# A change to a kernel

A Trainium2 kernel in raw Bass. Each change is traced through the code before it is run; then its result is given, and at the end why.

## The inputs

From the reference program:

~~~python
kernel_name = 'mk_conv_attn_hybrid_d2_conv_nchw256_r4_57004c'
~~~

The reference program's inputs, by name, type and shape:

~~~text
x: float32 [8, 64, 56, 56]
L0_conv_weight: float32 [64, 576]
L1_attn_Wq: float32 [64, 64]
L1_attn_bq: float32 [64]
L1_attn_Wk: float32 [64, 64]
L1_attn_bk: float32 [64]
L1_attn_Wv: float32 [64, 64]
L1_attn_bv: float32 [64]
L1_ffn_gate_w: float32 [64, 16]
L1_ffn_gate_b: float32 [16]
L1_ffn_w1: float32 [16, 64, 128]
L1_ffn_w2: float32 [16, 64, 128]
L1_ffn_w3: float32 [16, 128, 64]
~~~

## The kernel

This version passes the check below. Parts that the changes do not touch are left out, as marked.

~~~python
import concourse.bass as bass
from concourse import mybir
from contextlib import ExitStack
f32 = mybir.dt.float32
f32r = mybir.dt.float32r
i32 = mybir.dt.int32
u32 = mybir.dt.uint32
ALU = mybir.AluOpType
ACT = mybir.ActivationFunctionType
AX = mybir.AxisListType
BATCHES, CHANNELS, SIDE = 8, 64, 56
TOKENS = SIDE * SIDE
ROWS = 8
CHUNK = ROWS * SIDE
CHUNKS = TOKENS // CHUNK
ALL = BATCHES * CHUNKS
TILE = 112
PER = CHUNK // TILE
TILES = TOKENS // TILE
PAD = SIDE + 2
TAPS = 9
KERNEL = 3
EXPERTS, HIDDEN, TOP = 16, 128, 2
SLOTS = 128
SORTED_MOST = TOP * TOKENS // SLOTS + EXPERTS - 1
SLICE = -(-SORTED_MOST // CHUNKS)
# ... lines 27 to 31 left out
def most_tiles(chunks):
    return -(-TOP * chunks * CHUNK // SLOTS) + EXPERTS - 1
class Group:
    def __init__(self, image, first, chunks, tile, size):
        self.image, self.first, self.chunks, self.tile, self.size = image, first, chunks, tile, size
        self.end = CHUNKS * image + first + chunks
        self.pairs = -(-most_tiles(chunks) // 2)
        self.slices = [min(size, self.pairs - k) for k in range(0, self.pairs, size)]
        self.part = slice(first * PER, (first + chunks) * PER)
        self.tiles = chunks * PER
        self.routed_at, self.room = self.end, tile + 2 * self.pairs
LONE_PAIRS = 4
GROUPS = [Group(image, 0, CHUNKS, 0, PAIRS) for image in range(BATCHES - 1)]
GROUPS.append(Group(BATCHES - 1, 0, FIRST_PART, 0, LONE_PAIRS))
GROUPS.append(Group(BATCHES - 1, FIRST_PART, CHUNKS - FIRST_PART, 2 * GROUPS[-1].pairs, LONE_PAIRS))
GROUP_SLICES = [(g, k, pairs) for g, group in enumerate(GROUPS) for k, pairs in enumerate(group.slices)]
SLICES = len(GROUP_SLICES)
SLICES_BEFORE = [sum(len(group.slices) for group in GROUPS[:g]) for g in range(len(GROUPS) + 1)]
LONE, DOUBLE = SLICES_BEFORE[BATCHES - 1], SLICES_BEFORE[BATCHES - 2]
SORTED_ROOM = [max(group.tile + 2 * group.pairs for group in GROUPS if group.image % 2 == p) for p in range(2)]
assert SORTED_MOST == most_tiles(CHUNKS)
def group_of(m):
    return next(g for g, group in enumerate(GROUPS) if m < group.end)
def fx_buffer(e):
    return (e - DOUBLE) % 2 if e >= DOUBLE else 0
# ... lines 57 to 71 stand in the diff
TURN = LONE + LAG["experts"]
EXPERTS_END = SLICES + LAG["experts"]
CODES_AT = {CHUNKS * (g + 1) + 3: g for g in range(BATCHES - 1)}
CODES_AT.update({GROUPS[-2].routed_at + 1: BATCHES - 1, TURN: BATCHES})
SCATTERS_LAST = {GROUPS[-2].routed_at + 1: (0, 1), GROUPS[-2].routed_at + 2: (2, 3), ALL: (4, 5, 6)}
LAST = LATE + 2 * CHUNKS - 1
STEPS = [(0, "pre", "normed"), (1, "pre", "conv"), (2, "pre", "convolved"), (3, "pre", "tokens"),
         (4, "post", "attended"), (4, "post", "residual"), (6, "post", "norm2a"), (7, "post", "norm2b"), (8, "post", "apply2"),
         (9, "stats", "stats"), (10, "post", "turned2"), (10, "pre", "norm1a"), (11, "post", "gate"), (11, "pre", "norm1b"),
         (12, "post", "logits"), (13, "stats", "mean"), (13, "stats", "deviation"), (14, "stats", "variance"), (14, "stats", "scale"),
         (14, "pre", "apply1"), (15, "post", "picked"), (16, "pre", "turned"), (16, "post", "compared"), (16, "post", "gate_exp"),
         (17, "post", "gates")]
EXPERT_STEPS = sorted(
# ... lines 85 to 94 left out
KEY_TILES = -(-TOKENS // 128)
COMBINE_AT_LAST, COMBINED_AT_LAST = (KEY_TILES, KEY_TILES + 3), (KEY_TILES + 2, KEY_TILES + 5)
GIVING = TILES - KEY_TILES
# ... lines 98 to 100 left out
LAST_GROUP = KEY_TILES // GROUP * GROUP - GROUP
assert 0 < GIVING < PER and FILLED <= KEY_TILES - OWN
WIDE = 128
FULL = CHUNK // WIDE
# ... lines 105 to 109 left out
def early(n):
    return (4, 1, 5, 1, 5, 1, 5)[n % CHUNKS] if 2 <= n < ALL else 0
def maximum_of(n, m):
    if n == 0:
        return divmod(m, FULL + 1)
    many = FULL * (CHUNKS - 1)
    if m < many or passes(n) == BOTH:
        return m // FULL, m % FULL
    return (m - many, FULL) if m < many + CHUNKS - 1 else (CHUNKS - 1, m - many - CHUNKS + 1)
def queries_of(n, j):
    c = n % CHUNKS
    first = c % QUERIES * CHUNK + j * WIDE + (CHUNK - FULL * WIDE) * (c % 2)
    return slice(first, first + (CHUNK - FULL * WIDE if c == CHUNKS - 1 and j == FULL else WIDE))
def wait_apart(engine, sem, value):
    engine.wait_ge(sem, value)
    engine.nop(nofuse=True)
def moved(count, parity):
    return (count + 1 - parity) // 2 * ROWS_MOVED
# ... lines 128 to 134 left out
class At:
    def __init__(self, u, c):
        self.u, self.c, self.static = u, c, isinstance(c, int)
        self.n = CHUNKS * u + c
        self.attends = 0 <= u < BATCHES
        self.beside = self.n < ALL
        self.ahead = self.attends and not (u == BATCHES - 1 and self.static and c == CHUNKS - 1)
        self.asks = self.attends and self.n + 2 < ALL
        self.routes = next((g for g, group in enumerate(GROUPS) if group.routed_at == self.n), None)
        self.ask_at = ASK_AT
        self.max_to = MAX_TO_FEW if passes(self.n + 1) == BOTH else MAX_TO
        self.next_u = u + 1 if self.static and c == CHUNKS - 1 else u
        self.next_c = 0 if self.static and c == CHUNKS - 1 else c + 1
    def index(self, stage):
        return min(max(self.n - LAG[stage], 0), SLICES if stage == "experts" else ALL)
    def active(self, stage):
        if stage == "stats":
            return 0 <= self.u + 2 < BATCHES
# ... lines 153 to 173 stand in the diff
        return COMBINED_AT_LAST[place] if self.n == ALL else COMBINED_AT[place]
# ... lines 175 to 183 stand in the diff
        if self.n >= EXPERTS_END:
            return []
        ends = self.n in (TURN - 1, EXPERTS_END - 1)
        first = self.n if self.n in (ALL, TURN) else self.n - 1
        return [At(*divmod(n, CHUNKS)) for n in range(first, self.n + ends) if ALL <= n < EXPERTS_END]
    def combined_before(self):
        return sum(len(At(*divmod(n, CHUNKS)).combines()) for n in range(self.n))
    def batch(self, stage):
        return GROUPS[self.group()].image if stage == "experts" else (self.n - LAG[stage]) // CHUNKS
# ... lines 193 to 198 left out
    def pairs_before(self):
        return sum(pairs for _, _, pairs in GROUP_SLICES[:self.index("experts")])
    def chunk(self, stage):
        if stage == "experts":
            return GROUP_SLICES[self.index("experts")][1]
        return self.index(stage) - CHUNKS * self.batch(stage)
def alone_pairs(at):
    bodies = range(ALL, TURN) if at.n < TURN else range(TURN, EXPERTS_END)
    return [(mine, pair) for mine in (At(*divmod(n, CHUNKS)) for n in bodies) for pair in range(mine.pair_count())]
def expert_steps(at):
    if at.beside:
        return [(i, name, at, pair) for i, _, name, pair in EXPERT_STEPS
                if at.active("experts") and pair < at.pair_count()]
    if not at.active("experts"):
        return []
    steps, pairs = [], alone_pairs(at)
    here = [k for k, (mine, _) in enumerate(pairs) if mine.n == at.n]
    if here[-1] == len(pairs) - 1:
        here += [len(pairs) + k for k in range(3)]
    for place, k in enumerate(here):
        for name, behind in (("fx", 0), ("hidden", 1), ("gated", 1), ("down", 3), ("turn", 2)):
            if 0 <= k - behind < len(pairs):
                steps.append((at.steps() - KEY_TILES + 1 + 4 * place, name) + pairs[k - behind])
    return steps
def iterations(body):
    for n in range(LAST + 1):
        body(At(*divmod(n, CHUNKS)))
FIRST = At(-2, CHUNKS - 1)
LEADS = [At(-1, c) for c in range(CHUNKS)]
ZEROS_AT = (1, 2, 3, 4)
ZEROS = [(p, c) for p in range(2) for c in range(-(-SORTED_ROOM[p] // SLICE))]
def build(nc, x, conv_w, wq, bq, wk, bk, wv, bv, gate_w, gate_b, w1, w2, w3, out):
    def scratch(name, shape):
        return nc.dram_tensor(name, shape, f32, kind="Internal").ap()
    sorted_x = [scratch(f"sorted_x{p}", (SORTED_ROOM[p] * SLOTS, 2 * CHANNELS)) for p in range(2)]
    sorted_y = [scratch(f"sorted_y{p}", (SORTED_ROOM[p] * SLOTS, CHANNELS)) for p in range(2)]
    kept = scratch("kept", (ALL, TILE, PER * CHANNELS))
# ... lines 236 to 238 left out
    with ctx:
        def sb(name, shape, dt=f32):
            return ctx.enter_context(nc.sbuf_tensor(name, shape, dt))
        def pb(name, shape, dt=f32):
            return ctx.enter_context(nc.psum_tensor(name, shape, dt))
        ident = sb("ident", [128, 128])
        pair_mean = sb("pair_mean", [128, 128])
        before = sb("before", [TILE, TILE])
# ... lines 247 to 252 left out
        not_first = {n: sb(f"not_first{n}", [TILE, EXPERTS * n]) for n in sorted({group.tiles for group in GROUPS})}
# ... lines 254 to 262 left out
        w12 = [sb(f"w12_{part}", [128, EXPERTS, 2 * HIDDEN], f32r) for part in ("hi", "lo")]
# ... lines 264 to 269 left out
        gn_mean, gn_d, gn_q, gn_e, gn_var, gn_rstd, gn_bias = [
            sb(f"gn_{n}", [128, 1]) for n in ("mean", "d", "q", "e", "var", "rstd", "bias")]
# ... lines 272 to 282 left out
        k_a = [sb(f"k_a{p}", [128, KEY_TILES * 128], f32r) for p in range(2)]
        v_s = [sb(f"v_s{p}", [128, KEY_TILES, CHANNELS]) for p in range(2)]
        v_give = sb("v_give", [TILE, GIVING, CHANNELS])
        q_a = sb("q_a", [128, QUERIES, CHUNK], f32r)
        q_b = sb("q_b", [128, QUERIES_LOW, CHUNK], f32r)
        prob = [sb(f"prob{i}", [128, CHUNK]) for i in range(PROBS)]
        max_part = [sb(f"max_part{p}", [WIDE, FULL + 1, CHUNKS]) for p in range(2)]
        max_neg = sb("max_neg", [WIDE, 2 * FULL + 1])
# ... lines 291 to 297 stand in the diff
        top8_i = sb("top8_i", [TILE, PER, 8], u32)
        top_f = sb("top_f", [TILE, PER, TOP])
        pick1 = sb("pick1", [TILE, EXPERTS, TILES])
        pick2 = sb("pick2", [TILE, EXPERTS, TILES])
        gates = sb("gates", [TILE, 4, 2, TILES])
        gate_d = sb("gate_d", [TILE, PER])
        gate_e = sb("gate_e", [TILE, PER])
        picks = sb("picks", [TILE, EXPERTS, TILES])
        in_tile = sb("in_tile", [TILE, EXPERTS, TILES])
        upto = sb("upto", [TILE, EXPERTS, TILES])
# ... lines 308 to 316 left out
        slot_f = sb("slot_f", [TILE, TOP, TILES])
        slot = sb("slot", [TILE, 4, TOP, TILES], u32)
# ... lines 319 to 329 left out
        got = [[sb(f"got{p}_{m}", [TILE, PER, CHANNELS]) for m in range(TOP)] for p in range(2)]
# ... lines 331 to 337 left out
        ps_y = pb("ps_y", [128, 512])
        ps_z = pb("ps_z", [128, 512])
        started = ctx.enter_context(nc.semaphore("started"))
        names = """weights_in w12_in w_twice wt_done wt_ready aug_link aug_ready qk_prod_done qk_hi_ready qk_ready consts pool_chain
# ... lines 342 to 345 left out
            qa_ready max_done max_red maxneg_ready shiftT_done shift_ready s_done p_ready pv_done
# ... lines 347 to 356 left out
        def tiles(c):
            return bass.ds(c * PER, PER)
# ... lines 359 to 362 left out
        def keys_of(p, c):
# ... lines 364 to 367 left out
            return [(0, own, k[:, KEY_TILES - OWN:KEY_TILES, 0:TILE]), (own, CHUNK, k[:, 0:FILLED, TILE:128])]
# ... lines 369 to 377 left out
        def _(sp):
# ... lines 379 to 405 left out
            def load_slice(at, part):
# ... lines 407 to 414 left out
                if part == 0:
                    for parity in range(2):
                        wait_apart(sp, s[f"scattered{parity}"], moved(GROUPS[nxt.group()].end, parity))
                if e > DOUBLE:
                    wait_apart(sp, s["s_done"], ONE + (BATCHES - 1) * CHUNKS * KEY_TILES)
# ... lines 420 to 423 left out
                sp.dma_start(fx_of[fx_buffer(e)][:, 2 * first:2 * last, :, :],
                             sorted_x[b % 2][bass.ds((nxt.slice_tile() + 2 * first) * SLOTS, 2 * (last - first) * SLOTS)]
                             .rearrange("(t p) (a c) -> p t a c", p=SLOTS, a=2))\
                    .then_inc(s[("fx_a_in", "fx_b_in", "fx2_a_in", "fx2_b_in")[2 * fx_buffer(e) + part]], 16)
# ... lines 428 to 440 left out
            def give(at):
                wait_apart(sp, s["xn_ready"], ONE + at.index("pre") + 1)
# ... lines 443 to 445 left out
            def store_experts(at):
                for mine in at.stores():
                    e, b, many = mine.index("experts"), mine.batch("experts"), 2 * mine.pair_count()
# ... lines 449 to 452 left out
                    sp.dma_start(sorted_y[b % 2][bass.ds(mine.slice_tile() * SLOTS, many * SLOTS)]
                                 .rearrange("(t p) c -> p t c", p=SLOTS), fy[e % 2][:, 0:many, :]).then_inc(s[f"fy_out{e % 2}"], 16)
# ... lines 455 to 457 left out
            def body(at, following=None):
# ... lines 459 to 497 left out
                if at.attends:
# ... lines 499 to 504 left out
            for at, nxt in zip(LEADS, LEADS[1:] + [At(0, 0)]):
                after = At(*divmod(nxt.n + 1, CHUNKS))
                load_halo(after.u + 1, after.c, at.index("pre") + 2)
# ... lines 508 to 510 left out
            for n in range(LAST + 1):
                at, nxt = [At(*divmod(m, CHUNKS)) for m in (n, n + 2)]
                body(at, (nxt.u + 1, nxt.c) if nxt.u + 1 < BATCHES else None)
            sp.wait_ge(s["stored"], ONE + 16 * ALL)
        @block.gpsimd
        def _(pool):
# ... lines 517 to 523 left out
            chain(g.memset(ident[:], 0.0))
            chain(g.affine_select(out=ident[:], in_=ident[:], compare_op=ALU.not_equal, fill=1.0, base=0,
# ... lines 526 to 546 left out
            for many, starts in not_first.items():
                chain(g.memset(starts[:], 1.0))
                chain(g.memset(starts[:].rearrange("p (e t) -> p e t", t=many)[:, :, 0:1], 0.0))
            chain(g.memset(xg[:], 0.0))
            for p in range(2):
                chain(g.memset(v_s[p][96:128, :, :], 0.0))
                chain(g.memset(v_s[p][0:TILE, :, 0:1], 1.0))
                chain(g.memset(key_tiles(p)[:, FILLED:KEY_TILES, TILE:128].bitcast(f32), 0.0))
# ... lines 555 to 564 left out
            def zero(p, c):
                many = min(SLICE, SORTED_ROOM[p] - c * SLICE)
                for half in range(2):
                    g.dma_start(sorted_x[p][c * SLICE * SLOTS:(c * SLICE + many) * SLOTS, half * CHANNELS:(half + 1) * CHANNELS]
                                .rearrange("(t p) c -> p t c", p=SLOTS), fy[0][:, 0:many, :])\
                        .then_inc(s["zeroed"], 16)
            def scatter(m, j):
                b, c = divmod(m, CHUNKS)
                if j == 0:
                    scatter_waits(m, b)
# ... lines 575 to 581 stand in the diff
                    wait_apart(pool, s[f"scattered{m % 2}"], m // 2 * ROWS_MOVED)
                wait_apart(pool, s["r_xn_ready"], ONE + m + 1)
                if b >= 2:
                    wait_apart(pool, s["fx_a_in"], ONE + (b - 1) * CHUNKS * 16)
                    wait_apart(pool, s["fx_b_in"], ONE + (b - 1) * (CHUNKS - 1) * 16)
            def gather(k, j):
                b, c = divmod(k, CHUNKS)
                if j == 0:
                    gather_waits(k, b)
                tile = c * PER + j
                for m in range(TOP):
                    g.indirect_dma_start(
                        out=got[k % 2][m][:, j, :], out_offset=None, in_=sorted_y[b % 2][0:GROUPS[group_of(k)].room * SLOTS],
                        in_offset=bass.IndirectOffsetOnAxis(ap=slot[:, b % 4, m, tile:tile + 1], axis=0)).then_inc(s[f"gathered{k % 2}"], 16)
# ... lines 596 to 601 left out
            def norm1(at):
                wait_apart(pool, s["ln_link"], ONE + (at.index("pre") + 1) * 6)
                g.tensor_tensor(ln_s[:, 3, :], ln_s[:, 2, :], minus_half[0:TILE, :], ALU.pow).then_inc(s["ln_rstd"], 1)
            def norm2(at):
                wait_apart(pool, s["ln2_link"], ONE + (at.index("post") + 1) * 6)
                g.tensor_tensor(ln2_s[:, 3, :], ln2_s[:, 2, :], minus_half[0:TILE, :], ALU.pow).then_inc(s["r_rstd"], 1)
            def group_rstd(b):
                wait_apart(pool, s["gn_var_ready"], ONE + b + 1)
                g.tensor_tensor(gn_rstd[:], gn_var[:], minus_half[:, 0:1], ALU.pow).then_inc(s["gn_rstd_ready"], 1)
# ... lines 611 to 636 stand in the diff
            group_rstd(1)
            iterations(body)
        @block.scalar
        def _(act):
            a = nc.scalar
            act.wait_ge(started, 1)
            def normed(at):
                n = at.index("pre")
                act.wait_ge(s["gn_scale_ready"], ONE + at.batch("pre") + 1)
# ... lines 646 to 653 left out
            def tokens(at):
                n = at.index("pre")
# ... lines 656 to 658 left out
                a.activation(tok[:, tokens_of(n), :].rearrange("p (h j) c -> p h j c", h=2),
                             ps_y[0:TILE, 0:PER * CHANNELS].rearrange("p (j h c) -> p h j c", j=2, h=2), ACT.Copy)\
                    .then_inc(s["tok_ready"], 1)
            def turned(at):
                n = at.index("pre")
                act.wait_ge(s["xt_done"], ONE + n + 1)
                for first, last, to in keys_of(at.batch("pre") % 2, at.c):
                    done = a.activation(to, ps_y[:, first:last].rearrange("p (t k) -> p t k", k=to.shape[2]), ACT.Copy)
                done.then_inc(s["k_ready"], 1)
            def turned2(at):
                r = at.index("post")
                act.wait_ge(s["r_t_done"], ONE + r + 1)
                act.wait_ge(s["logit_done"], ONE + r)
                a.activation(xn2T[:], ps_y[:, 0:CHUNK], ACT.Copy).then_inc(s["r_t_ready"], 1)
            def gate_exp(at):
                r = at.index("post")
# ... lines 675 to 677 left out
            def combined(k):
                act.wait_ge(s["c_t_done"], ONE + k + 1)
                act.wait_ge(s["stored"], ONE + k * 16)
                a.activation(out_s[:], ps_y[0:CHANNELS, 0:CHUNK], ACT.Copy).then_inc(s["out_ready"], 1)
                if k >= LATE_CHUNK:
                    wait_apart(act, s["out_ready"], ONE + k + 1)
                    act.dma_start(out_v[k // CHUNKS, :, cols(k % CHUNKS)], out_s[:]).then_inc(s["stored"], 16)
                    if k + 2 < ALL:
# ... lines 686 to 688 left out
            def expert(at, name, pair):
# ... lines 690 to 694 left out
                elif name == "hidden":
# ... lines 696 to 699 left out
                elif name == "turn":
# ... lines 701 to 703 left out
                elif name == "down":
# ... lines 705 to 710 left out
            events = {"normed": normed, "tokens": tokens, "turned": turned,
# ... lines 712 to 720 left out
            def body(at):
                experts = expert_steps(at)
                for i in range(at.steps()):
                    if at.attends:
                        act.wait_ge(s["s_done"], ONE + at.n * KEY_TILES + (i + 1))
                        a.activation(prob[(at.n * KEY_TILES + i) % PROBS][:], ps_s[(at.n * KEY_TILES + i) % 2][:, 0:CHUNK], ACT.Exp).then_inc(s["p_ready"], 1)
                    if i == Z_AFTER and at.active("post"):
                        act.wait_ge(s["pv_done"], ONE + (at.index("post") + 1) * KEY_TILES)
                        act.wait_ge(s["outp_done"], ONE + at.index("post"))
# ... lines 730 to 756 left out
        def _(dve):
# ... lines 758 to 761 left out
            def expert_weights(pair):
                dve.wait_ge(s["w12_in"], ONE + (pair + 1) * 4 * 16)
                for m, raw in enumerate((th, up)):
                    hi, lo = [part[:, bass.ds(pair * 2, 2), m * HIDDEN:(m + 1) * HIDDEN] for part in w12]
                    v.tensor_copy(hi, raw[:]).then_inc(s["w12_link"], 1)
# ... lines 767 to 779 left out
            def stats(at):
# ... lines 781 to 800 left out
            def scale(b):
                link = Link(dve, s["gn_link"], b * 4 + 3)
                dve.wait_ge(s["gn_var_done"], ONE + b + 1)
                v.tensor_scalar(gn_var[:], ps_y[:, 1:2], GN_EPS, None, ALU.add).then_inc(s["gn_var_ready"], 1)
# ... lines 805 to 807 left out
            def border(at):
                n = at.index("pre")
# ... lines 810 to 813 left out
            def conv(at):
                n = at.index("pre")
# ... lines 816 to 819 left out
            def norm1a(at):
                n = at.index("pre")
                dve.wait_ge(s["tok_ready"], ONE + n + 1)
                centre(Link(dve, s["ln_link"], n * 6), tok[:, tokens_of(n), :], ln_c, ln_s)
            def norm1b(at):
                spread(Link(dve, s["ln_link"], at.index("pre") * 6 + 3), ln_c, ln_s)
            def apply1(at):
                n, p = at.index("pre"), at.batch("pre") % 2
                link = Link(dve, s["xn_link"], n * 2)
                dve.wait_ge(s["ln_rstd"], ONE + n + 1)
                if at.c < CHUNKS - 1:
                    parts = [(slice(0, PER), v_s[p][0:TILE, tiles(at.c), KEYS])]
                else:
                    parts = [(slice(0, OWN), v_s[p][0:TILE, KEY_TILES - OWN:KEY_TILES, KEYS]),
                             (slice(OWN, PER), v_give[:, :, KEYS])]
                    dve.wait_ge(s["given"], ONE + at.batch("pre") * (TILE // GIVEN) * 16)
# ... lines 836 to 846 left out
            def next_queries(n):
                dve.wait_ge(s["qa_ready"], ONE + n + 1)
                v.tensor_tensor(q_b[:, n % QUERIES_LOW, :], ps_y[:, 0:CHUNK], q_a[:, n % CHUNKS % QUERIES, :].bitcast(f32), ALU.subtract)\
# ... lines 850 to 857 left out
            def max_total(n):
# ... lines 859 to 862 left out
                elif n % CHUNKS < CHUNKS - 1:
# ... lines 864 to 868 left out
            def attended(at):
                r = at.index("post")
                dve.wait_ge(s["outp_done"], ONE + r + 1)
                dve.wait_ge(s["t_out_dma"], ONE + r * 16)
                o = ps_y[0:TILE, 0:PER * OCOLS].rearrange("p (t c) -> p t c", c=OCOLS)
# ... lines 874 to 879 left out
                        op0=ALU.mult, op1=ALU.add)
                last.then_inc(s["o_used"], 1)
            def norm2a(at):
                r = at.index("post")
                dve.wait_ge(s["o_used"], ONE + r + 1)
                centre(Link(dve, s["ln2_link"], r * 6), t_now[:], ln2_c, ln2_s)
            def norm2b(at):
# ... lines 887 to 897 stand in the diff
                v.tensor_tensor(lo, ln2_c[:], hi.bitcast(f32), ALU.subtract).then_inc(s["r_xn_ready"], 1)
            def logits(at):
                r = at.index("post")
                dve.wait_ge(s["logit_done"], ONE + r + 1)
                link = Link(dve, s["r_link"], r * 4)
                v.tensor_tensor(logit[:], ps_y[0:TILE, 0:PER * EXPERTS].rearrange("p (t e) -> p t e", e=EXPERTS),
                                gate_bb[:].unsqueeze(1).to_broadcast([TILE, PER, EXPERTS]), ALU.add)\
# ... lines 905 to 909 left out
            def picked(at):
                link = Link(dve, s["r_link"], at.index("post") * 4 + 1)
# ... lines 912 to 915 left out
            def compared(at):
                here, link = tiles(at.chunk("post")), Link(dve, s["r_link"], at.index("post") * 4 + 2)
                link(v.tensor_copy(top_f[:], top8_i[:, :, 0:TOP]))
                for m, pick in enumerate((pick1, pick2)):
# ... lines 920 to 923 left out
            def gates_of(at):
                r, b, here = at.index("post"), at.batch("post"), tiles(at.chunk("post"))
# ... lines 926 to 932 left out
            def by_expert(b, at):
                tiles = GROUPS[b].tiles
                return at[:].rearrange("p e t -> p (e t)")[:, 0:EXPERTS * tiles].rearrange("p (e t) -> p e t", t=tiles)
            def route_pick(b):
                group = GROUPS[b]
                dve.wait_ge(s["gate_ready"], ONE + group.end)
                v.tensor_tensor(by_expert(b, picks), pick1[:, :, group.part], pick2[:, :, group.part], ALU.add)\
                    .then_inc(s["picks_ready"], 1)
            def route_total(b, link):
                dve.wait_ge(s["total_done"], ONE + b + 1)
                v.tensor_copy(flat_part(b, in_tile), ps_y[0:TILE, 0:EXPERTS * GROUPS[b].tiles]).then_inc(s["total_ready"], 1)
                dve.wait_ge(s["total_ready"], ONE + b + 1)
            def flat_part(b, at):
                return at[:].rearrange("p e t -> p (e t)")[:, 0:EXPERTS * GROUPS[b].tiles]
            def route_rank(b, link):
                tiles = GROUPS[b].tiles
                link(v.tensor_tensor_scan(flat_part(b, upto), not_first[tiles][:], flat_part(b, in_tile), 0.0, ALU.mult, ALU.add))
                link(v.tensor_scalar(total_i[:], by_expert(b, upto)[:, :, tiles - 1], float(SLOTS - 1), None, ALU.add))
                link(v.tensor_tensor(flat_part(b, upto), flat_part(b, upto), flat_part(b, in_tile), ALU.subtract))
                dve.wait_ge(s["rank_done"], ONE + b + 1)
                v.tensor_tensor(flat_part(b, upto), flat_part(b, upto), ps_y[0:TILE, 0:EXPERTS * tiles], ALU.add).then_inc(s["rank_ready"], 1)
# ... lines 954 to 960 left out
            def route_start(b, link):
                link(v.tensor_tensor(by_expert(b, upto), by_expert(b, upto),
                                     run_start[:].unsqueeze(2).to_broadcast([TILE, EXPERTS, GROUPS[b].tiles]), ALU.add))
            def route_slot(b, link, m):
                here = GROUPS[b].part
                link(v.tensor_tensor(by_expert(b, picks), (pick1, pick2)[m][:, :, here], by_expert(b, upto), ALU.mult))
                link(v.tensor_reduce(slot_f[:, m, here], by_expert(b, picks).rearrange("p e t -> p t e"), AX.X, ALU.add))
            def route_slots(b, link):
                group = GROUPS[b]
                to, found = slot[:, group.image % 4, :, group.part], slot_f[:, :, group.part]
# ... lines 971 to 973 left out
            def route_experts(b, link, part):
# ... lines 975 to 999 left out
            def combine(k):
                b, c = divmod(k, CHUNKS)
                dve.wait_ge(s[f"gathered{k % 2}"], (k // 2 + 1) * ROWS_MOVED)
# ... lines 1003 to 1012 left out
            events = {"normed": border, "convolved": conv, "norm1a": norm1a, "norm1b": norm1b,
# ... lines 1014 to 1074 left out
            for m in range(TAPS):
                row, at_col = m // KERNEL, m % KERNEL
# ... lines 1077 to 1082 left out
            v.tensor_scalar(qk_hi[:], ps_y[:, 0:128], 0.125, None, ALU.mult).then_inc(s["qk_hi_ready"], 1)
# ... lines 1084 to 1110 left out
        def _(pe):
# ... lines 1112 to 1133 left out
            def shift(n):
                pe.wait_ge(s["maxneg_ready"], ONE + n + 1)
                part = CHUNK - FULL * WIDE
                full = [(j, slice(0, WIDE)) for j in range(FULL)]
                tiles = [(FULL, slice(WIDE - part, WIDE))] + [(FULL + 1 + j, here) for j, here in full] if n % CHUNKS % 2 \
                    else full + [(FULL, slice(0, part))]
                first = 0
                for j, here in tiles:
                    many = here.stop - here.start
                    last = t.transpose(ps_y[:, first:first + many], max_neg[here, j:j + 1].to_broadcast([many, 128]), ident[here, here])
                    first += many
                last.then_inc(s["shiftT_done"], 1)
            def scores(at, i):
# ... lines 1147 to 1150 left out
                t_of = at.n * KEY_TILES + i
# ... lines 1152 to 1155 left out
                t.matmul(ps_s[t_of % 2][:, 0:CHUNK], k_a[p][:, keys], low, start=False, stop=True).then_inc(s["s_done"], 1)
            def weigh(n, u, first, many=2):
# ... lines 1158 to 1160 left out
                for i in range(first, KEY_TILES if first == LAST_GROUP else first + many):
                    pe.wait_ge(s["p_ready"], ONE + n * KEY_TILES + (i + 1))
                    side = 64 * (i % 2)
                    t.matmul(ps_o[side:side + CHANNELS, 0:CHUNK], v_s[u % 2][:, i, :], prob[(n * KEY_TILES + i) % PROBS][:],
                             start=(i < 2), stop=(i >= KEY_TILES - 2)).then_inc(s["pv_done"], 1)
# ... lines 1166 to 1174 left out
            def conv(at):
                n = at.index("pre")
# ... lines 1177 to 1187 left out
            def tokens(at):
                n = at.index("pre")
                bank_y.take(("tok_ready", n + 1))
                wait_apart(pe, s["xconv_ready"], ONE + n + 1)
                for j in range(2):
                    last = t.transpose(ps_y[0:TILE, j * 128:(j + 1) * 128], x_conv[:, j * TILE:(j + 1) * TILE], ident[:])
                last.then_inc(s["tt_done"], 1)
            def turned(at):
                n = at.index("pre")
                bank_y.take(("k_ready", n + 1))
                pe.wait_ge(s["xn_ready"], ONE + n + 1)
                for j in range(PER):
                    last = t.transpose(ps_y[:, j * TILE:(j + 1) * TILE],
                                       xn[:, j, :, :].bitcast(f32).rearrange("p a b -> p (a b)"),
                                       ident[0:TILE, 0:TILE])
                last.then_inc(s["xt_done"], 1)
            def queries(n, u, c):
                bank_y.take(("q_ready", n + 1))
                pe.wait_ge(s["k_ready"], ONE + n + 1)
                for first, last, keys in keys_of(u % 2, c):
                    t.matmul(ps_y[:, first:last], qk_hi[:], keys, start=True, stop=False)
                    done = t.matmul(ps_y[:, first:last], qk_lo[:], keys, start=False, stop=True)
                done.then_inc(s["q_done"], 1)
            def attended(at):
                r = at.index("post")
                bank_y.take(("o_used", r + 1))
                pe.wait_ge(s["z_ready"], ONE + r + 1)
                for j in range(PER):
                    last = t.matmul(ps_y[0:TILE, j * OCOLS:(j + 1) * OCOLS], z_s[:, j * TILE:(j + 1) * TILE], w_out[:],
                                    start=True, stop=True)
                last.then_inc(s["outp_done"], 1)
            def turned2(at):
                r = at.index("post")
# ... lines 1221 to 1227 stand in the diff
                bank_y.take(("logit_used", r + 1))
                for j in range(PER):
                    last = t.matmul(ps_y[0:TILE, j * EXPERTS:(j + 1) * EXPERTS], xn2T[:, j * TILE:(j + 1) * TILE],
                                    gate_s[:], start=True, stop=True)
                last.then_inc(s["logit_done"], 1)
            def combined(k):
                bank_y.take(("out_ready", k + 1))
                wait_apart(pe, s["c_ready"], ONE + k + 1)
                for j in range(PER):
                    last = t.transpose(ps_y[:, j * TILE:(j + 1) * TILE], t_out[:, j, :], ident[0:TILE, 0:TILE])
                last.then_inc(s["c_t_done"], 1)
            def mean(at):
                if at.static and at.c == CHUNKS - 1:
# ... lines 1241 to 1243 left out
                    t.matmul(ps_y[:, 0:1], pair_mean[:], gn_mv[:, 0:1], start=True, stop=True).then_inc(s["gn_mean_done"], 1)
            def variance(at):
                if at.static and at.c == CHUNKS - 1:
                    b = at.u + 2
                    pe.wait_ge(s["gn_dev_ready"], ONE + b + 1)
                    t.matmul(ps_y[:, 1:2], pair_mean[:], gn_e[:], start=True, stop=True).then_inc(s["gn_var_done"], 1)
            def routed(b, weights):
                many = EXPERTS * GROUPS[b].tiles
                return t.matmul(ps_y[0:TILE, 0:many], weights[:], picks[:].rearrange("p e t -> p (e t)")[:, 0:many], start=True, stop=True)
# ... lines 1253 to 1260 left out
            def expert(at, name, pair):
                f = at.pairs_before() + pair
                if name == "fx":
                    e = at.index("experts")
                    fx_in = (("fx_a_in", "fx_b_in"), ("fx2_a_in", "fx2_b_in"))[fx_buffer(e)]
                    for part in range(2):
                        if pair == FX_PARTS[part][0]:
                            pe.wait_ge(s[fx_in[part]], ONE + fx_loads(e, part) * 16)
# ... lines 1269 to 1272 left out
                    for j in range(2):
                        last = t.transpose(ps_z[:, j * SLOTS:(j + 1) * SLOTS],
                                           fx_of[fx_buffer(e)][:, 2 * pair + j, :, :].rearrange("p a b -> p (a b)"), ident[:])
                    last.then_inc(s["fx_t_done"], 1)
                    for part, (first, last) in enumerate(FX_PARTS):
                        if pair == first:
                            code = pe.value_load(
                                codes[0:1, at.group() % 4, bass.ds(at.chunk("experts"), 1), part:part + 1]
# ... lines 1281 to 1283 left out
                elif name == "hidden":
                    (bank_x if at.beside else bank_h[f % 2]).take(("hid_ready", f + 1))
                    pe.wait_ge(s["fxT_ready"], ONE + f + 1)
                    for j in range(2):
                        for part in range(2):
                            last = t.matmul((ps_x if at.beside else ps_s[f % 2])[:, j * 2 * HIDDEN:(j + 1) * 2 * HIDDEN], fxT[:, j * SLOTS:(j + 1) * SLOTS],
                                            w12[part][:, bass.ds(picked[2 * f + j], 1), :].rearrange("p a b -> p (a b)"),
                                            start=(part == 0), stop=(part == 1))
                    last.then_inc(s["h_done"], 1)
                elif name == "turn":
                    (bank_x if at.beside else bank_turn).take(("ht_ready", f + 1))
                    pe.wait_ge(s["hid_ready"], ONE + f + 1)
                    for j in range(2):
                        last = t.transpose((ps_x if at.beside else ps_m[0])[:, j * SLOTS:(j + 1) * SLOTS], hid[:, j, :],
                                           ident[:])
                    last.then_inc(s["ht_done"], 1)
                elif name == "down":
# ... lines 1301 to 1307 left out
            events = {"conv": conv, "tokens": tokens, "turned": turned,
                      "attended": attended, "turned2": turned2, "gate": gate, "mean": mean,
                      "variance": variance}
            def body(at):
                pre, post = (at.index(n) for n in ("pre", "post"))
# ... lines 1313 to 1392 left out
def max_passes(at):
    mine = [(at.n + 1, m) for m in range(early(at.n + 1), passes(at.n + 1))]
    many, ahead = len(mine), early(at.n + 2)
# ... lines 1396 to 1405 left out
    for many in counts + (KEY_TILES - len(counts)) * [0]:
# ... lines 1407 to 1410 left out
def kernel(**inputs):
# ... lines 1412 to 1416 left out
    for name in INPUTS:
        a = np.ascontiguousarray(inputs[name])
        arrays[f"in_{name}"] = a
        args.append(nc.dram_tensor(f"in_{name}", a.shape, mybir.dt.from_np(a.dtype), kind="ExternalInput").ap())
    args.append(nc.dram_tensor("out_x", (BATCHES, CHANNELS, SIDE, SIDE), f32, kind="ExternalOutput").ap())
    build(nc, *args)
    return run_bass_kernel_spmd(nc, [arrays], core_ids=[0]).results[0]["out_x"]
~~~

## The check

Each version is built for the chip and then run in the instruction-level simulator with its race detector on. The run must end, and the outputs must be finite and agree with the reference within bounds. A version can fail by a data race, a semaphore race, a deadlock, NaN or inf, wrong values, a read of memory that it has not written, or a refusal by the build. The simulator fills memory that was never written with NaN and refuses most reads of bytes that still belong to an earlier tile.

## Change 1, to the kernel above

~~~diff
--- before.py
+++ after.py
@@ -57,15 +57,20 @@
 def fx_loads(e, part):
     return sum(1 for k in range(e + 1) if fx_buffer(k) == fx_buffer(e) and GROUP_SLICES[k][2] > FX_PARTS[part][0])
 OCOLS = CHANNELS + 1
+XN2S = CHUNKS + 1
 GN_EPS, LN_EPS = 1e-5, 1e-5
 ONE = 1
 ROWS_MOVED = 16 * TOP * PER
 assert SLICE % 2 == 0 and TOKENS % CHUNK == 0
 LAG = {"pre": -CHUNKS, "post": 1, "experts": CHUNKS + 4}
-SCATTERS = ((0,), (1, 2), (3, 4), (5, 6), (), (), ())
-ROW, ROWS_AT = 3, (8, 13, 18, 23)
-COMBINES = {5: (0, 1), 6: (2,), 8: (3, 4), 9: (5,), 10: (6,)}
-COMBINES_LAST = {5: (0, 1), 6: (2, 3), 7: (4, 5), 8: (6,)}
+SCATTERED_TO = (0, 0, 9, 19, PER * CHUNKS)
+COMBINES = {4: ((1, 0),), 5: ((0, 1), (1, 2)), 6: ((0, 3), (1, 4)), 8: ((0, 5), (1, 6))}
+COMBINES_LAST = {4: ((1, 0),), 5: ((0, 1), (1, 2)), 6: ((0, 3), (1, 4)), 7: ((0, 5),), 8: ((0, 6),)}
+GATHERS = {4: (0, 1), 5: (2, 3), 6: (4, 5), 7: (6,)}
+NORM2_AT, NORM1_AT, RSTD_AT = 7, 11, 14
+MOVES_AT = {4: (13, 16, 19, 22), 8: (1, 4, 8, 12, 15, 17, 19, 21), 9: (1, 4, 8, 11, 13, 15, 17, 19, 21),
+            10: (0, 2, 4, 8, 12, 14, 16, 18, 20, 22)}
+MOVES_AT_STORED = (4, 8, 12, 14, 16, 18, 20, 22)
 COMBINE_AT, COMBINED_AT = (0, 18, 21), (2, 21, 23)
 LATE = ALL + 5
 LATE_CHUNK = ALL - 2 * CHUNKS
@@ -153,21 +158,25 @@
         return 0 <= self.n - LAG[stage] < (SLICES if stage == "experts" else ALL)
     def scatters(self):
         if self.n in SCATTERS_LAST:
-            return [CHUNKS * (BATCHES - 1) + c for c in SCATTERS_LAST[self.n]]
-        return [CHUNKS * (self.u - 1) + c for c in SCATTERS[self.c]] if 0 <= self.u - 1 < BATCHES - 1 else []
-    def row(self):
-        return max(ROW, -(-len(self.moves()) // len(ROWS_AT)))
+            first = CHUNKS * (BATCHES - 1)
+            return [(first + c, j) for c in SCATTERS_LAST[self.n] for j in range(PER)]
+        if not 0 <= self.u - 1 < BATCHES - 1 or self.c + 1 >= len(SCATTERED_TO):
+            return []
+        return [(CHUNKS * (self.u - 1) + tile // PER, tile % PER)
+                for tile in range(SCATTERED_TO[self.c], SCATTERED_TO[self.c + 1])]
+    def gathers(self):
+        if self.n >= ALL:
+            return [k for _, k in At(*divmod(self.n + 1, CHUNKS)).combines()]
+        return [CHUNKS * image + c for image, place in ((self.u - 3, self.c + CHUNKS), (self.u - 2, self.c))
+                if 0 <= image < BATCHES - 2 for c in GATHERS.get(place, ())]
     def combines(self):
         if self.n >= LATE:
             return [(2, ALL - 2 * CHUNKS + self.n - LATE)] if self.n <= LAST else []
-        chunks = ()
         for image, place in ((self.u - 3, self.c + CHUNKS), (self.u - 2, self.c)):
             table = COMBINES_LAST if image == BATCHES - 3 else COMBINES
             if place in table and 0 <= image < BATCHES - 2:
-                chunks = table[place]
-                break
-        first = 0 if self.n > ALL else 2 - len(chunks)
-        return [(first + slot, CHUNKS * image + c) for slot, c in enumerate(chunks)]
+                return [(slot, CHUNKS * image + c) for slot, c in table[place]]
+        return []
     def combine_at(self, place):
         return COMBINE_AT_LAST[place] if self.n == ALL else COMBINE_AT[place]
     def combined_at(self, place):
@@ -175,9 +184,14 @@
     def steps(self):
         return 2 * KEY_TILES if self.n == ALL else KEY_TILES
     def moves(self):
-        out = [("scatter", m, j) for m in self.scatters() for j in range(PER)]
-        back = [("gather", k, j) for _, k in At(*divmod(self.n + 1, CHUNKS)).combines() for j in range(PER)]
-        return out + back if self.c else back + out
+        out = [("scatter", m, j) for m, j in self.scatters()]
+        back = [("gather", k, j) for k in self.gathers() for j in range(PER)]
+        return [move for two in zip(back, out) for move in two] if len(back) == len(out) else back + out
+    def moves_at(self):
+        many = len(self.moves())
+        if self.c == 4 and many == 2 * PER:
+            return MOVES_AT_STORED
+        return MOVES_AT[many] if many in MOVES_AT else [i * (KEY_TILES - 1) // many for i in range(many)]
     def stores(self):
         if self.attends:
             return [self] if self.active("experts") else []
@@ -291,7 +305,7 @@
         z_s = sb("z_s", [128, CHUNK])
         row_inv = sb("row_inv", [TILE, PER])
         t_now = sb("t_now", [TILE, PER, CHANNELS])
-        xn2 = sb("xn2", [TILE, TILES, 2, CHANNELS], f32r)
+        xn2 = sb("xn2", [TILE, XN2S * PER, 2, CHANNELS], f32r)
         xn2T = sb("xn2T", [128, CHUNK])
         logit = sb("logit", [TILE, PER, EXPERTS])
         top8 = sb("top8", [TILE, PER, 8])
@@ -575,7 +589,7 @@
                 for k in range(TOP):
                     g.indirect_dma_start(
                         out=sorted_x[b % 2], out_offset=bass.IndirectOffsetOnAxis(ap=slot[:, b % 4, k, c * PER + j:c * PER + j + 1], axis=0),
-                        in_=xn2[:, c * PER + j, :, :].bitcast(f32).rearrange("p a c -> p (a c)"), in_offset=None).then_inc(s[f"scattered{m % 2}"], 16)
+                        in_=xn2[:, m % XN2S * PER + j, :, :].bitcast(f32).rearrange("p a c -> p (a c)"), in_offset=None).then_inc(s[f"scattered{m % 2}"], 16)
             def scatter_waits(m, b):
                 wait_apart(pool, s["slots_ready"], ONE + group_of(m) + 1)
                 if m >= 2:
@@ -611,26 +625,31 @@
             def body(at):
                 if at.n == CHUNKS:
                     pool.wait_ge(s["zeroed"], 2 * 16 * len(ZEROS))
+                events = []
                 if at.active("post"):
-                    norm2(at)
-                row = at.row()
-                later = row if len(at.moves()) > row and (at.c or at.moves()[0][0] == "gather") else 0
-                if later == 0 and at.active("pre"):
-                    norm1(at)
-                for place, (kind, chunk, j) in enumerate(at.moves()):
-                    if later and place == later and at.active("pre"):
+                    events.append((NORM2_AT if at.attends else -1, 0, "norm2", None, None))
+                if at.active("pre"):
+                    events.append((NORM1_AT, 0, "norm1", None, None))
+                if at.active("stats") and at.c == CHUNKS - 1:
+                    events.append((RSTD_AT, 0, "rstd", None, None))
+                events += [(step, 1) + move for step, move in zip(at.moves_at(), at.moves())]
+                for step, _, kind, chunk, j in sorted(events, key=lambda event: event[:2]):
+                    if kind == "norm2":
+                        norm2(at)
+                    elif kind == "norm1":
                         norm1(at)
-                    if place % row == 0 and at.attends:
-                        wait_apart(pool, s["s_done"], ONE + at.n * KEY_TILES + ROWS_AT[place // row])
-                    if kind == "scatter":
-                        scatter(chunk, j)
+                    elif kind == "rstd":
+                        group_rstd(at.u + 2)
                     else:
-                        gather(chunk, j)
+                        if at.attends:
+                            wait_apart(pool, s["s_done"], ONE + at.n * KEY_TILES + step + 1)
+                        if kind == "scatter":
+                            scatter(chunk, j)
+                        else:
+                            gather(chunk, j)
                 if at.n in ZEROS_AT:
                     for k in range(at.n - ZEROS_AT[0], len(ZEROS), len(ZEROS_AT)):
                         zero(*ZEROS[k])
-                if at.active("stats") and at.c == CHUNKS - 1:
-                    group_rstd(at.u + 2)
             group_rstd(0)
             for at in LEADS:
                 norm1(at)
@@ -887,11 +906,11 @@
                 spread(Link(dve, s["ln2_link"], at.index("post") * 6 + 3), ln2_c, ln2_s)
             def apply2(at):
                 r = at.index("post")
-                if r >= CHUNKS:
-                    dve.wait_ge(s[f"scattered{(r - CHUNKS) % 2}"], ((r - CHUNKS) // 2 + 1) * ROWS_MOVED)
+                if r >= XN2S:
+                    dve.wait_ge(s[f"scattered{(r - XN2S) % 2}"], ((r - XN2S) // 2 + 1) * ROWS_MOVED)
                 dve.wait_ge(s["r_rstd"], ONE + r + 1)
                 link = Link(dve, s["xn2_link"], r * 2)
-                hi, lo = [xn2[:, tiles(at.chunk("post")), part, :] for part in range(2)]
+                hi, lo = [xn2[:, tiles(r % XN2S), part, :] for part in range(2)]
                 link(v.tensor_tensor(ln2_c[:], ln2_c[:], ln2_s[:, 3, :].unsqueeze(2).to_broadcast([TILE, PER, CHANNELS]),
                                      ALU.mult))
                 link(v.tensor_copy(hi, ln2_c[:]))
@@ -1221,7 +1240,7 @@
                 bank_y.take(("r_t_ready", r + 1))
                 wait_apart(pe, s["r_xn_ready"], ONE + r + 1)
                 for j in range(PER):
-                    last = t.transpose(ps_y[:, j * TILE:(j + 1) * TILE], xn2[:, at.chunk("post") * PER + j, :, :].bitcast(f32).rearrange("p a c -> p (a c)"), ident[0:TILE, 0:TILE])
+                    last = t.transpose(ps_y[:, j * TILE:(j + 1) * TILE], xn2[:, r % XN2S * PER + j, :, :].bitcast(f32).rearrange("p a c -> p (a c)"), ident[0:TILE, 0:TILE])
                 last.then_inc(s["r_t_done"], 1)
             def gate(at):
                 r = at.index("post")
~~~

### Trace

Step 1, the hunks in order.
- Constants: `XN2S` = 8, `SCATTERED_TO`, new `COMBINES` with explicit slots, `GATHERS`, and step tables for the Pool queue.
- `At`: `scatters` returns (chunk, j), `gathers` is new, `combines` has explicit slots, and `moves`/`moves_at` replace `row`.
- `xn2`: 28 tiles become 32, each `[2, 64]` of 4 bytes.
- `scatter`, `apply2` and `turned2` index `xn2` by chunk modulo 8.
- Pool `body`: norm2, norm1, rstd and the moves are sorted by step.

Step 2, the ring. TOKENS = 3136, CHUNK = 448, CHUNKS = 7, PER = 4, KEY_TILES = 25. Chunk r is written in body n = r+1 at `xn2[:, tiles(r % XN2S), part, :]`. The last slot ends at tile 32, equal to the allocation. The scatter reads `m % XN2S * PER + j` and PE reads `r % XN2S * PER + j`; precedence gives (m % 8)*4 + j, so all three agree. The shape and dtype of each operand are unchanged.

Step 3, does a write of slot r%8 follow the read of chunk r-8? `apply2` waits on `scattered{(r-8)%2}` for `((r-8)//2+1)*128`. ROWS_MOVED is 16*2*4 = 128, and each chunk gives 4*2*16 = 128. For r = 8 the wait is scattered0 >= 128, which only chunk 0 fills, since `scatter_waits` holds chunk 2 until `m // 2 * ROWS_MOVED` = 128. Chunk r-6 cannot add to the count early, so no partial completion can stand in for another. The full multiple of 16 means that the data has landed. PE's read of chunk r-8 in `turned2` came eight bodies earlier and lies behind `r_t_ready`, `logit_done` and `gate_ready`, the chain that routing needed before any scatter. The ring write is ordered.

Step 4, can the `apply2` wait deadlock? Image b scatters in u = b+1: c=1 tiles 0..8, c=2 tiles 9..18, c=3 tiles 19..27, and c=0 none. All 28 are issued once.
- n=9 (c=2), r=8 needs chunk 0, issued at n=8.
- n=11, r=10 needs chunk 2: tile 8 at n=8 and tiles 9..11 at n=9.
- n=13, r=12 needs chunk 4: tiles 16..18 at n=9 and tile 19 at n=10.
- n=15, r=14 needs chunk 6, issued at n=10.
Every scatter needed comes from an earlier body. Tail: n=55, r=54 needs chunk 46, scattered by n=52. n=56, r=55 needs chunk 47, also by n=52.

Step 5, Pool order inside a body. Norm2 sits at 7 and `norm2b` at 7; `apply2` is at 8. Norm1 sits at 11 with `norm1b` at 11 and `apply1` at 14. Rstd sits at 14 with `variance`/`scale` at 14. Moves before norm2 wait for `s_done` up to step 7 or 8 in count, which PE's scores can reach before `apply2`. A tie at step 11 puts norm1 first by the key `(step, 0)`. Nothing here waits on its own successor.

Step 6, does a scatter before norm2 wait for slots that need norm2? At c=1 the first scatter is at step 1 and waits for `slots_ready` of the group. The old table scattered chunk 0 at c=0, ahead of the c=1 norm2 on the same queue, so slots were already required before step 8 of c=1. The new demand for full images is no stronger. For the split image, body 54 has 16 moves: steps `i*24//16` = 0,1,3,4,..., with the first scatter at 1, before norm2. The old body put norm2 ahead of it. If group 7's slots came only after step 8 of body 54, this would be a cycle. The lines that place route steps are left out. If they are relative to `routed_at`, as full images suggest, the same bound serves.

Step 7, gathers against combines for image b at u = b+2. Place 4 gathers chunks 0 and 1 at (4,8,12,14) and (16,...,22); combine 0 is at step 18, after the four moves of chunk 0. Place 5 combines 1 at step 0 and 2 at 18, and gathers 2 at 1,4,8,12 and 3 at 15 on. Place 6 combines 3 and 4, and gathers 4 and 5 likewise. Place 7 gathers 6, place 8 combines 5 and 6. Reuse of `got`: gather 3 needs combine 1 (same body, step 0), gather 4 needs combine 2 (earlier body), gather 5 needs combine 3 (step 0), gather 6 needs combine 4 (earlier body). Each wait has its producer ahead. The combine's count `(k // 2 + 1) * ROWS_MOVED` still matches. The wait inside `gather_waits` is left out.

Step 8, last expert slice of image b. Lag 11 puts it at n = 7b+17, place 3 at u = b+2. Gathers begin at place 4, as before, now from step 4. The stored-slice wait is in left-out lines, but its producer belongs to the previous body.

Step 9, tail of image 5 (u=7). n=53: combine 0. n=54: 1,2, and its gather 2 occupies even places at steps 0,3,6,9, before 18. n=55: 3,4 with gathers 4,5. n=56: combine 5 in slot 0; `gathers` takes combines of 57, chunk 6. n=57: combine 6. Each of the seven chunks is combined and gathered once. n=60 gathers for LATE = 61. Empty moves give an empty step list, with no division. At n=56 norm2 is at -1, before the scatter of chunk 55, which needs its `r_xn_ready`.

Step 10, does the new combine at n=53 cross routing in `ps_y`? SCATTERS_LAST covers chunks 0..3 with two bodies before ALL, so FIRST_PART is 4 and routing starts at 53, after gates at step 17. Combine slot 1 now takes steps 18 to 21 there. PE guards the bank by `bank_y.take`, so overlap is excluded; a crossed wait would need differing order between DVE, ACT and PE within one step. Those loops are left out, so this remains a risk.

Step 11, c=3 moves now end at step 21. `load_slice` waits on both scattered counts through `moved(...)`; the producers stay in c=3 as before. `sorted_x` reuse still waits on `fx_a_in` and `fx_b_in` at j=0, and chunk 0 of a full image is now scattered later than before.

Step 12, space. `xn2` grows by 4*2*64*4 = 2048 bytes per partition. The total cannot be formed from the printed lines.

Step 13, weighing. No certain fault appears. The riskiest access is the DVE write into the slot of chunk r-8, closed by the `scattered` wait in `apply2`. What remains is the unseen routing order at bodies 53 and 54, which would hang, and the 2 KiB of growth. The forecast is a pass.

Verdict before the run: it passes the check (chance of passing: 77 in 100).

### Result

The version passed the check. It also gave the right result on a Trainium2 chip.

## Why change 1 passed

A near version deadlocked:

~~~text
DeadlockException: Deadlock detected!
simulate(): machine quiescent with 17 timeline(s) still parked — deadlock:
  Core 0: PE waits for DVE, DVE waits for PL, PL waits for PE.
  Core 0: PE is stuck at I-32887 (Matmult, kernel.py:1217): xn_ready (Sem144) is 28 and must be >= 29. DVE I-18036 (TensorTensor, kernel.py:862) would add 1, but comes 9 instructions after I-18023, where DVE is stuck; 28 more instructions would add to it.
  Core 0: DVE is stuck at I-18023 (TensorTensor, kernel.py:823): gn_rstd_ready (Sem131) is 5 and must be >= 6. PL I-3304 (TensorTe
~~~

From that version to this one:

~~~diff
--- before.py
+++ after.py
@@ -68,5 +68,5 @@
 COMBINES_LAST = {4: ((1, 0),), 5: ((0, 1), (1, 2)), 6: ((0, 3), (1, 4)), 7: ((0, 5),), 8: ((0, 6),)}
 GATHERS = {4: (0, 1), 5: (2, 3), 6: (4, 5), 7: (6,)}
-NORM2_AT, NORM1_AT = 7, 11
+NORM2_AT, NORM1_AT, RSTD_AT = 7, 11, 14
 MOVES_AT = {4: (13, 16, 19, 22), 8: (1, 4, 8, 12, 15, 17, 19, 21), 9: (1, 4, 8, 11, 13, 15, 17, 19, 21),
             10: (0, 2, 4, 8, 12, 14, 16, 18, 20, 22)}
@@ -631,4 +631,6 @@
                 if at.active("pre"):
                     events.append((NORM1_AT, 0, "norm1", None, None))
+                if at.active("stats") and at.c == CHUNKS - 1:
+                    events.append((RSTD_AT, 0, "rstd", None, None))
                 events += [(step, 1) + move for step, move in zip(at.moves_at(), at.moves())]
                 for step, _, kind, chunk, j in sorted(events, key=lambda event: event[:2]):
@@ -637,4 +639,6 @@
                     elif kind == "norm1":
                         norm1(at)
+                    elif kind == "rstd":
+                        group_rstd(at.u + 2)
                     else:
                         if at.attends:
@@ -647,6 +651,4 @@
                     for k in range(at.n - ZEROS_AT[0], len(ZEROS), len(ZEROS_AT)):
                         zero(*ZEROS[k])
-                if at.active("stats") and at.c == CHUNKS - 1:
-                    group_rstd(at.u + 2)
             group_rstd(0)
             for at in LEADS:
~~~

The easiest place to break was the last body of each image. For u from 2 to 5 at c=6, `GATHERS` place 6 gives chunks 4 and 5. That is eight moves at steps 1, 4, 8, 12, 15, 17, 19 and 21, and each waits for `ONE + at.n * KEY_TILES + step + 1` on `s_done`.

The near version ran `group_rstd(at.u + 2)` after all of them. Its message gives the cycle: PE needs `xn_ready` 29, DVE needs `gn_rstd_ready` 6, and Pool waits for PE. Those values fit `ONE + n + 1` with n=27 and `ONE + b + 1` with b=4, which is body 20 (u=2, c=6), the first such body with moves. PE's `turned` is step 16, so the Pool wait is likely a later move's `s_done`; the message is cut before naming it.

`events.append((RSTD_AT, 0, "rstd", None, None))` with RSTD_AT = 14 puts the power after the move at 12, whose wait is only 13 scores, and before the one at 15. `variance` and `scale` are at 14 too.

The earlier kernel also ended the body with `group_rstd`. There c=6 had no moves while stats were active: `SCATTERS[6]` is empty, and the next body's combines were at place 7, absent from `COMBINES`. The deciding rule, from code and message, is that Pool issues in order, so a wait must not precede the producer it depends on.

The trace in hindsight. The forecast was right. Step 5 decided it, but thinly: it matched rstd at 14 to `variance` and `scale` and never walked a c=6 body with its eight gathers, where the near version hung.

One part of step 5 is false: "up to step 7 or 8 in count". The last move before norm2 at 7 is at step 6, in the 16-move bodies, so the count is at most 7; the tabled lists stop at step 4, count 5.

Steps 6, 8, 10 and 12 rested on left-out lines. The pass settles, for the simulator, that the routing order at bodies 53 and 54 does not hang and that the added 2048 bytes fit. The chip run gave the right result.

To carry over. When waits on another engine's progress are spread through an in-order queue's body, check every producer issued after them against the step at which that other engine needs it, in each body where both occur.
